# Three-stage gated long convolution, layer normalisation and SwiGLU feed-forward layer

A Trainium2 kernel in raw Bass, and a series of changes to it. Each change is traced through the code, then its result is given.

Each of the five queues has its own instruction stream inside one block, and semaphores placed by hand order them. The first part projects the input and runs twelve convolution units (three filters by four channel groups): the tensor engine forms local Toeplitz products, oscillator states and readouts, the vector engine multiplies and gathers, the scalar engine splits and evacuates, and GpSimd applies the gates. The second part walks sixteen tiles of 128 positions by four batches: residual add on GpSimd, a first normalisation, a gated feed-forward on the tensor engine, a second sum, a second normalisation and a store. Two-deep and three-deep buffers in SBUF carry tiles between engines, and PSUM banks and SBUF bytes of the first part are used again by the second. The last tile is finished in two halves so that its first store can start early.

## The inputs

The reference program's inputs, by name, type and shape:

~~~text
L0_attn_X: float32 [4, 2048, 256]
L0_attn_Wp: float32 [256, 1024]
L0_attn_bp: float32 [1024]
L0_attn_Wf: float32 [256, 768]
L0_attn_bf: float32 [768]
L0_ffn_w_gate: int32 [768, 256]
L0_ffn_w_up: int32 [768, 256]
L0_ffn_w_down: int32 [256, 768]
~~~

## The kernel

This version passes the check below. Parts that the changes do not touch are left out, as marked.

~~~python
from contextlib import ExitStack
import numpy as np
import concourse.bass as bass
from concourse import mybir
F32 = mybir.dt.float32
F16 = mybir.dt.float16
I32 = mybir.dt.int32
F32R = mybir.dt.float32r
ALU = mybir.AluOpType
ACT = mybir.ActivationFunctionType
P = 128
NB, T, D = 4, 2048, 256
NS = 3
NA = T // P
NG, CG = 4, 64
W = NB * CG
KEEP = 47
NF = P // 2
NU = NS * NG
NE = NA - 1
NQ, CQ = 8, 8
QW = CQ * NB
NSUB, CS = 4, 16
NPAIR = NA // 2
NGATE = NPAIR + 1
TSLOT = 3
XTS = 3
XSS = 4
PBK = 4
KT = D // P
NL = 2 * P
HID = 768
HM = HID // P
NTOK = NB * P
NSEG = 8
EPS = 1e-5
XS = 2.0 ** 10
HS = 2.0 ** -2
QS = 1.0 / 127.0
def program(nc, XT, X, WP, BP, WF, BFC, BFR, POSR, CM, CB, EF, EI, ONES, IDENT, WGT, WUT, WDT, OUT):
    fscr_ap = nc.dram_tensor("filter_rows", [NS * D, NL * 2], F16).ap()
    gate_ap = nc.dram_tensor("gates", [NS, NA, P, NG * W], F32).ap()
    with ExitStack() as ctx:
        def sb(name, shape, dt=F32, scope=ctx):
            return scope.enter_context(nc.sbuf_tensor(name, shape, dt))
        def sem(name):
            return ctx.enter_context(nc.semaphore(name))
        def turned(i):
            return i % 2
        def taps(m):
            return slice(0, P) if turned(m // 2) else slice(P - 1, NL - 1)
        bank = [ctx.enter_context(nc.psum_tensor(f"bank{i}", [P, 512], F32)) for i in range(8)]
# ... lines 53 to 67 left out
        with ExitStack() as ffn:
# ... lines 69 to 72 left out
            zz = sb("zz", [P, NB, D], F32, ffn)
            oo = sb("oo", [P, 2, NB, D], F32, ffn)
        ef = sb("ef", [P, NA, 2, P], F16)
        ei = sb("ei", [P, 2, T])
# ... lines 77 to 80 left out
        with ExitStack() as ffn:
# ... lines 82 to 86 left out
            xl = sb("xl", [P, 2, KT, NTOK], F16, ffn)
            x1 = sb("x1", [P, 2, NB, D], F32, ffn)
            x1n = sb("x1n", [P, 3, NB, D], F32, ffn)
        xs = sb("xs", [P, XSS, 2, KT, P], F32R)
# ... lines 91 to 95 left out
        wf = sb("wf", [P, 2, NS * D])
        st0 = sb("st0", [P, 2, NG, W])
        yh0 = sb("yh0", [P, NA, W], F16)
        yl0 = sb("yl0", [P, NA, W], F16)
        toep = sb("toep", [P, TSLOT, CS, 2 * P], F16)
        yh1 = sb("yh1", [P, NA, W], F16)
        yl1 = sb("yl1", [P, NA, W], F16)
        with nc.sbuf_tensor("wps", [P, 2, KT, (NS + 1) * D], F32R) as wps:
            pass
        gate = sb("gate", [P, NA, W])
        yh, yl = (yh0, yh1), (yl0, yl1)
        junk = yl1[:, 0:NA // NSEG]
        zl = x1[:, 0]
        wg = wq[:, 0].rearrange("p (k h) -> p k h", k=KT)
        wu = wq[:, 1].rearrange("p (k h) -> p k h", k=KT)
        wd = wq[:, 2].rearrange("p (k h) -> p k h", k=HM)
        wp = toep[:, 0].rearrange("p c l -> p (c l)").bitcast(F32).rearrange("p (k e) -> p k e", k=KT)
        st = (st0, toep[:, 2].rearrange("p c l -> p (c l)").bitcast(F32).rearrange("p (s g w) -> p s g w", s=2, g=NG))
        frow = yl0[:].rearrange("p a w -> p (a w)")[:, 0:NS * D // P * NL * 2].rearrange("p (m l h) -> p m l h", h=2, l=NL)
        ftmp = yh1[:].rearrange("p a w -> p (a w)").bitcast(F32)[:, 0:NS * D]
        b_state, b_out, b_y, b_norm = bank[1], bank[4:6], bank[6], bank[7]
        b_proj = bank[2:6]
        b_t, b_g, b_u, b_d = (bank[0], bank[6]), (bank[7], bank[2]), (bank[3], bank[1]), (bank[4], bank[5])
        s_wf = sem("s_wf")
        wp_in = [sem(f"wp_in{k}") for k in range(3)]
# ... lines 121 to 160 left out
        w_in = [sem(f"w_in{k}") for k in range(4)]
        w_cast = sem("w_cast")
        xr_in = [sem(f"xr_in{k}") for k in range(2)]
        x1_ready = sem("x1_ready")
# ... lines 165 to 168 left out
        root_ready = sem("root_ready")
        rstd = sem("rstd")
        const_ready = sem("const_ready")
        x1n_ready = sem("x1n_ready")
        tr_done = sem("tr_done")
        xh_ready = sem("xh_ready")
        xl_ready = sem("xl_ready")
        g_done = sem("g_done")
        u_done = sem("u_done")
        sg_ready = sem("sg_ready")
        hf_ready = sem("hf_ready")
        hh_ready = sem("hh_ready")
        hl_ready = sem("hl_ready")
        hl_last = sem("hl_last")
        oo_last = sem("oo_last")
        d_done = sem("d_done")
        zz_ready = sem("zz_ready")
        oo_ready = sem("oo_ready")
        out_done = [sem(f"out_done{k}") for k in range(2)]
        xview = X.rearrange("b (a t) d -> t a b d", t=P)
        oview = OUT.rearrange("b (a t) d -> t a b d", t=P)
        w_src = [w[:, h * n:(h + 1) * n] for w, n in ((WGT, 1), (WUT, 1), (WDT, HM // 2)) for h in range(2)]
        NT = NA * NB
        c_bank = (bank[6], bank[7], bank[1])
        def scale(u):
            return scl[:, u % 3:u % 3 + 1].bitcast(F32)
        def unscale(u):
            return iscl[:, u % 3:u % 3 + 1].bitcast(F32)
        def slot(s):
            return (s - NSUB) % TSLOT
        def b_toep(u, q):
            return bank[2] if u and q % 2 else bank[0]
        def loads(s):
            return 16 * ((s - NSUB - 1) // TSLOT + 1)
        def staged(m):
            return 16 * (m // 2 + 1)
        def add_x(eng, k):
            eng.tensor_tensor(x1[:, k % 2].rearrange("p b (g c) -> p b g c", g=NG),
                              y[:, :, k, :].rearrange("p g (c b) -> p b g c", b=NB),
                              xr[:, k % 2].rearrange("p b (g c) -> p b g c", g=NG), ALU.add).then_inc(x1_ready, 1)
        def count1(k):
            return 3 if k == 0 else k * 2 + 2
        def count2(k):
            return k * 2 + 3 if k + 2 < NA else NA + k
        with nc.Block() as block:
            @block.sync
            def _(sp):
                def load_x(m):
                    sp.dma_start(xt[:, m % XTS], XT[:, :, m % NA]).then_inc(xt_in[m % XTS], 16)
                def load_filter(s):
                    u, j = s // NSUB, s % NSUB
                    i, g = u // NG, u % NG
                    src = bass.AP(tensor=fscr_ap.tensor, offset=(i * D + g * CG + j * CS) * (2 * NL),
                                  ap=[[2, P], [2 * NL, CS], [1, 2 * P]])
                    sp.dma_start(toep[:, slot(s)], src).then_inc(toep_in[slot(s)], 16)
                def load_piece(q):
                    src = bass.AP(tensor=fscr_ap.tensor, offset=q * CQ * (2 * NL), ap=[[2, P], [2 * NL, CQ], [1, 2 * P]])
                    sp.dma_start(toep[:, 0, q % 2 * CQ:(q % 2 + 1) * CQ], src).then_inc(piece_in[q % 2], 16)
                def load_gate(u, q):
                    sp.dma_start(gate[:, 4 * q:4 * q + 4], gate_ap[u // NG, 4 * q:4 * q + 4, :, u % NG * W:(u % NG + 1) * W]
                                 .rearrange("a p w -> p a w")).then_inc(gate_in[q], 16)
                def load_rows(k):
                    sp.dma_start(xr[:, k % 2], xview[:, k]).then_inc(xr_in[k % 2], 16)
                def load_weights(e):
                    sp.dma_start(wi[:, e % 4].rearrange("p (k h) -> p k h", k=w_src[e].shape[1]), w_src[e]).then_inc(
                        w_in[e % 4], 16)
# ... lines 235 to 243 left out
                for m in range(2 * NA):
# ... lines 245 to 267 left out
                    if p == 0:
                        sp.dma_start(gate_ap[1, a], st[m % 2][:, 0].rearrange("p g w -> p (g w)")).then_inc(g_out[m % 2], 16)
                    else:
                        for s in range(2):
                            sp.dma_start(gate_ap[2 * s, a], st[m % 2][:, s].rearrange("p g w -> p (g w)")).then_inc(g_out[m % 2], 16)
# ... lines 273 to 280 left out
                for u in range(NU):
# ... lines 282 to 287 left out
                    for j in range(4):
                        s = NSUB * (u + 1) + j
                        if s + TSLOT < NU * NSUB:
                            sp.wait_ge(toep_done, 2 * s + 2)
                            load_filter(s + TSLOT)
                        if u < NU - 1:
                            if u < NU - NG:
                                sp.wait_ge(sq_done, NG * NSEG + u * NSEG + 2 * j + 2)
                            else:
                                sp.wait_ge(gated, u * NGATE + 2 * j + 3)
                            load_gate(u + 1, j)
                def store(k):
                    sp.wait_ge(oo_ready, k * NB + NB + 1)
                    sp.dma_start(oview[:, k], oo[:, k % 2]).then_inc(out_done[k % 2], 16)
                def store_half(k, h):
                    sp.wait_ge(oo_ready, k * NB + h + 3)
                    if h:
                        sp.wait_ge(oo_last, 1)
                    sp.dma_start(oview[:, k, 2 * h:2 * h + 2], oo[:, k % 2, 2 * h:2 * h + 2]).then_inc(out_done[k % 2], 16)
                for e in range(4, 6):
                    sp.wait_ge(w_cast, e - 3)
                    load_weights(e)
                for k in range(3):
                    sp.wait_ge(x1_ready, k + 1)
                    load_rows(k + 2)
                for k in range(NA):
                    if k + 5 < NA:
                        sp.wait_ge(x1_ready, k + 4)
                        load_rows(k + 5)
                    if k < NA - 1:
                        store(k)
                store_half(NA - 1, 0)
                store_half(NA - 1, 1)
                sp.wait_ge(out_done[0], NA // 2 * 16)
                sp.wait_ge(out_done[1], NA // 2 * 16 + 16)
            @block.tensor
            def _(pe):
# ... lines 325 to 337 left out
                def state(u, k):
                    n = u * NE + k
                    e0 = k if turned(u // NG) else NA - 1 - k
                    if k == 0:
                        pe.wait_ge(yl_ready, NQ * (u + 1))
                    if n >= 1:
                        pe.wait_ge(mult_done, n)
                    for q, (e, v) in enumerate(((0, yh), (0, yl), (1, yh))):
                        mm = pe.matmul(b_state[:, 0:W], ef[:, e0, e, :], v[u % 2][:, k, :],
                                       start=(k == 0 and q == 0), stop=(k == NE - 1 and q == 2), skip_group_check=True)
                    mm.then_inc(st_done, 1)
                def toeplitz(u, q, part):
                    m = u * NQ + q
                    s = u * NSUB + q // 2
                    if part == 0:
# ... lines 353 to 359 left out
                        if m >= 1:
                            pe.wait_ge(toep_out, m if m <= NQ else m - 1)
                    for c in range(part * CQ // 2, (part + 1) * CQ // 2):
                        lag = toep[:, slot(s) if u else 0, q % 2 * CQ + c, :].rearrange("p (t h) -> p h t", h=2)
# ... lines 364 to 370 left out
                def norm(u):
                    pe.wait_ge(sq_done, NG * NSEG if u < NG else NG * NSEG + (u - NG + 1) * NSEG)
                    pe.matmul(b_norm[:, 0:NSEG], ones[:], nrm[:, u % NG, :],
                              start=True, stop=True).then_inc(norm_done, 1)
                def readout(u, a):
                    n = u * NE + a - 1
                    m = u * NPAIR + (a - 1) // 2
                    e0 = NA - 1 - a if turned(u // NG) else a
                    half = (a - 1) % 2
                    if half == 0 and m >= 2:
                        pe.wait_ge(z_done, m - 1)
                    pe.wait_ge(mult_done, n + 1)
                    for h in range(2):
                        mm = pe.matmul(b_out[m % 2][:, half * W:(half + 1) * W], ei[:, h, e0 * P:(e0 + 1) * P],
                                       prod[:, n % 3, h, :], start=(h == 0), stop=(h == 1))
                    mm.then_inc(r_done, 1)
                def transposes(k):
                    pe.wait_ge(x1n_ready, k * NB + NB)
                    if k >= 1:
                        pe.wait_ge(xl_ready, k * KT)
                    for t in range(KT):
                        for b in range(NB):
                            mm = pe.transpose(b_t[t][:, b * P:(b + 1) * P], x1n[:, k % 3, b, t * P:(t + 1) * P], ident[:])
                        mm.then_inc(tr_done, 1)
                def ffn_up(k, m, wt, dst):
                    pe.wait_ge(xh_ready, k * KT + KT)
                    pe.wait_ge(xl_ready, k * KT + KT)
                    for t in range(KT):
                        for v in (xh, xl):
                            mm = pe.matmul(dst[:, :], wt[:, t, m * P:(m + 1) * P], v[:, k % 2, t, :],
                                           start=(t == 0 and v is xh), stop=(t == KT - 1 and v is xl))
                    return mm
                def gate_part(k, m):
                    if m >= 2 or k >= 1:
                        pe.wait_ge(sg_ready, k * HM + m - 1)
                    ffn_up(k, m, wg, b_g[m % 2]).then_inc(g_done, 1)
                def up_part(k, m):
                    if m >= 2 or k >= 1:
                        pe.wait_ge(hf_ready, k * HM + m - 1)
                    ffn_up(k, m, wu, b_u[m % 2]).then_inc(u_done, 1)
                def down(k):
                    pe.wait_ge(hh_ready, k * HM + HM)
                    pe.wait_ge(hl_ready, k * HM + HM)
                    pe.wait_ge(zz_ready, k * 2 + 1)
                    for b in range(NB):
                        for m in range(HM):
                            for h in (hh, hl):
                                mm = pe.matmul(b_d[b // 2][:, (b % 2) * D:(b % 2 + 1) * D],
                                               h[:, k % 2, m, b * P:(b + 1) * P], wd[:, m, :],
                                               start=(m == 0 and h is hh), stop=(m == HM - 1 and h is hl))
                        if b % 2:
                            mm.then_inc(d_done, 1)
# ... lines 423 to 460 left out
                for n in range(NT):
# ... lines 462 to 464 left out
                    if n == 8:
                        pe.wait_ge(norm_sum, 1)
                        norm(1)
                    if n % 6 == 4 and 1 <= n // 6 <= NQ:
                        toeplitz(0, n // 6 - 1, 0)
                        toeplitz(0, n // 6 - 1, 1)
                for u in range(NU + 1):
                    for k in range(NA):
                        if k == 0 and 1 <= u < NU:
                            toeplitz(u, NQ - 1, 1)
                        if u + 1 < NU:
                            if k % 2:
                                toeplitz(u + 1, k // 2, 0)
                            elif k:
                                toeplitz(u + 1, k // 2 - 1, 1)
                        if k == 1 and u + 2 < NU:
                            pe.wait_ge(norm_sum, u + 2)
                            norm(u + 2)
                        if k == 10 and u == NU - 1:
                            pe.wait_ge(id_in, 16)
                            pe.wait_ge(toep_out, NU * NQ)
                            transposes(0)
                        if u < NU and k < NE:
                            state(u, k)
                        if k >= 2 and u < NU:
                            readout(u, k - 1)
                        if k == 14 and u == NU - 1:
                            pe.wait_ge(w_cast, 6)
                            pe.wait_ge(norm_sum, NU)
                            gate_part(0, 0)
                        if k == NA - 1 and u == NU - 1:
                            up_part(0, 0)
                            gate_part(0, 1)
                            pe.wait_ge(mult_done, NU * NE)
                            up_part(0, 1)
                        if k == 0 and u >= 1:
                            readout(u - 1, NA - 1)
                for k in range(NA):
                    for m in range(HM):
                        if m >= 2 or k >= 1:
                            gate_part(k, m)
                            up_part(k, m)
                        if m == 1:
# ... lines 508 to 515 left out
            def _(act):
                def split(n):
                    m, b = n // NB, n % NB
                    if m == 0:
                        act.wait_ge(x0_in[b], 16)
                    elif b == 0:
                        act.wait_ge(xt_in[m % XTS], (m // XTS + (m % XTS > 0)) * 16)
                    if n >= XSS:
                        act.wait_ge(proj_done, n - XSS + 1)
                    src = xt[:, m % XTS][:, :, b, ::-1] if n < NT else xt[:, m % XTS][:, :, b, :]
                    nc.scalar.activation(xs[:, n % XSS, 0], src, ACT.Copy).then_inc(x_hi, 1)
                def weights(ks, cols):
                    nc.scalar.activation(wps[:, 0, ks, cols], wp[:, ks, cols], ACT.Copy).then_inc(wp_hi, 1)
                def first_squares(s):
                    act.wait_ge(proj_used, NB * (2 * s + 2))
                    for g in range(NG):
                        if NG * s + g:
                            act.wait_ge(sq_done, NG * s + g)
                        nc.scalar.activation(junk, y[:, g, 2 * s:2 * s + 2, :], ACT.Square,
                                             accum_out=nrm[:, g, s:s + 1]).then_inc(sq_done, 1)
                def high(u, q):
                    if q == 0:
                        act.wait_ge(scale_ready, u + 1)
                        if u >= 2:
                            act.wait_ge(st_done, (u - 1) * NE)
                    if u * NQ + q >= 1:
                        act.wait_ge(yl_ready, u * NQ + q)
# ... lines 543 to 547 left out
                def evacuate(u, q):
                    m = u * NQ + q
                    act.wait_ge(toep_done, m + 1)
                    nc.scalar.activation(
                        y[:, u % NG, :, q * QW:(q + 1) * QW].rearrange("p a (c b) -> p c a b", b=NB),
                        b_toep(u, q)[:, :].rearrange("p (c a b) -> p c a b", c=CQ, b=NB), ACT.Copy,
                        scale=unscale(u)).then_inc(toep_out, 1)
                def square(u, s):
                    act.wait_ge(gated, u * NGATE + s + 2)
                    nc.scalar.activation(gate[:, 2 * s:2 * s + 2], y[:, u % NG, 2 * s:2 * s + 2], ACT.Square,
                                         accum_out=nrm[:, u % NG, s:s + 1]).then_inc(sq_done, 1)
                def cast(e):
                    act.wait_ge(w_in[e % 4], (e // 4 + 1) * 16)
                    nc.scalar.activation(wq[:, e // 2, e % 2 * HID:(e % 2 + 1) * HID], wi[:, e % 4], ACT.Copy).then_inc(
                        w_cast, 1)
                def split_x(k):
                    act.wait_ge(tr_done, k * KT + KT)
                    for t in range(KT):
                        nc.scalar.activation(xh[:, k % 2, t, :], b_t[t][:, :], ACT.Copy, scale=XS).then_inc(xh_ready, 1)
                def silu(k, m):
                    act.wait_ge(g_done, k * HM + m + 1)
                    if m >= 3 or k >= 1:
                        act.wait_ge(hf_ready, k * HM + m - 2)
                    nc.scalar.activation(sg[:, m % 3, :], b_g[m % 2][:, :], ACT.Silu, scale=QS / XS).then_inc(sg_ready, 1)
                def high_h(k, m):
                    act.wait_ge(hf_ready, k * HM + m + 1)
                    nc.scalar.activation(hh[:, k % 2, m, :], hf[:, m % 3, :], ACT.Copy).then_inc(hh_ready, 1)
                def normalise(dst, src, slot, b, done):
                    nc.scalar.activation(dst[:, b, :], src[:, b, :], ACT.Identity, bias=nb[:, slot, b:b + 1],
                                         scale=rs[:, slot, b:b + 1]).then_inc(done, 1)
                def norm1(k, parts):
                    act.wait_ge(rstd, k + 1 if k < 2 else count1(k - 2))
                    for b in parts:
                        normalise(x1n[:, k % 3], x1[:, k % 2], 0, b, x1n_ready)
                def norm2(k):
                    if k >= 2:
                        act.wait_ge(out_done[k % 2], k // 2 * 16)
                    act.wait_ge(rstd, count2(k + 1))
                    for b in range(NB):
                        normalise(oo[:, k % 2], zz, 1, b, oo_ready)
# ... lines 588 to 660 left out
                    high_h(k, 1)
                    silu(k, 2)
                    if k + 2 < NA and k >= 1:
                        act.wait_ge(zz_ready, k * 2 + 1)
                    for m in range(3, HM):
                        silu(k, m)
                        high_h(k, m - 1)
                        if m < HM - 1 and k + 2 < NA:
                            norm1(k + 2, range(2 * m - 6, 2 * m - 4))
                    high_h(k, HM - 1)
                    if k >= 1:
                        norm2(k - 1)
                act.wait_ge(out_done[1], (NA // 2 - 1) * 16)
                for h in range(2):
                    act.wait_ge(rstd, 2 * NA + h)
                    normalise(oo[:, 1], zl, 0, 2 * h, oo_ready)
                    if h == 0:
                        normalise(oo[:, 1], zl, 0, 1, oo_ready)
            @block.vector
            def _(dve):
                def weights(ks, cols, count):
                    dve.wait_ge(wp_hi, count)
                    nc.vector.tensor_tensor(wps[:, 1, ks, cols], wp[:, ks, cols], wps[:, 0, ks, cols].bitcast(F32),
                                            ALU.subtract).then_inc(wp_lo, 1)
                def collect(n):
                    p, m, b = n // NT, n // NB, n % NB
                    s, a = m % 2, m % NA
                    src = b_proj[n % PBK]
                    if b == 0 and m >= 2:
                        dve.wait_ge(g_out[s], staged(m - 2) if m - 2 < NA else NA // 2 * 16 + ((m - 2 - NA) // 2 + 1) * 32)
                    dve.wait_ge(proj_done, n + 1)
                    if p == 0:
                        nc.vector.tensor_tensor(
                            y[:, :, a, :].rearrange("p g (c b) -> p g c b", b=NB)[:, :, :, b],
                            src[:, 0:D].rearrange("p (g c) -> p g c", g=NG),
                            bp[:, 0:D].rearrange("p (g c) -> p g c", g=NG), ALU.add)
                        nc.vector.tensor_tensor(
                            st[s][:, 0].rearrange("p g (c b) -> p (g c) b", b=NB)[:, :, b],
                            src[:, D:2 * D], bp[:, D:2 * D], ALU.add).then_inc(proj_used, 1)
                    else:
                        nc.vector.tensor_tensor(
                            st[s].rearrange("p s g (c b) -> p (s g c) b", b=NB)[:, :, b],
                            src[:, :], bp[:, 2 * D:4 * D], ALU.add).then_inc(proj_used, 1)
                def factors(u):
                    dve.wait_ge(norm_done, u + 1)
                    nc.vector.tensor_reduce(total[:], b_norm[:, 0:NSEG], mybir.AxisListType.X,
                                            ALU.add).then_inc(norm_sum, 1)
                    dve.wait_ge(norm_sum, u + 1)
                    nc.vector.tensor_scalar(ebits[:], total[:].bitcast(I32), 24, None,
                                            ALU.logical_shift_right).then_inc(ebits_ready, 1)
# ... lines 711 to 714 left out
                    nc.vector.tensor_scalar(iscl[:, k:k + 1], ebits[:], float(1 << 23), float(55 << 23),
                                            ALU.mult, ALU.add).then_inc(scale_ready, 1)
                def multiply(u, k):
                    n = u * NE + k
                    dve.wait_ge(st_done, n + 1)
                    if n >= 3:
                        dve.wait_ge(r_done, n - 2)
                    nc.vector.tensor_tensor(
                        prod[:, n % 3].rearrange("p r (c b) -> p r c b", b=NB),
                        b_state[:, 0:W].rearrange("p (c b) -> p c b", b=NB).unsqueeze(1).broadcast_to([P, 2, CG, NB]),
                        wfx[:, u].unsqueeze(3).broadcast_to([P, 2, CG, NB]), ALU.mult).then_inc(mult_done, 1)
                def coefficients(i):
                    dve.wait_ge(c_done, i + 1)
                    if i == 0:
                        dve.wait_ge(s_cm, 48)
                    for r in range(2):
                        sign = r == 1 and turned(i)
                        nc.vector.scalar_tensor_tensor(
# ... lines 733 to 735 left out
                            in1=c_bank[i][:, r * D:(r + 1) * D].rearrange("p (g c) -> p g c", c=CG),
                            op0=ALU.mult, op1=ALU.subtract if sign else ALU.add).then_inc(wfx_ready, 1)
                def gather(u, j):
                    m = u * NPAIR + j
                    a, count = 1 + 2 * j, 2 if j < NPAIR - 1 else 1
                    if j == 0:
                        dve.wait_ge(toep_out, NQ * (u + 1))
                    dve.wait_ge(r_done, u * NE + a - 1 + count)
                    nc.vector.scalar_tensor_tensor(
                        out=y[:, u % NG, a:a + count, :],
                        in0=b_out[m % 2][:, 0:count * W].rearrange("p (a w) -> p a w", w=W), scalar=unscale(u),
                        in1=y[:, u % NG, a:a + count, :], op0=ALU.mult, op1=ALU.add).then_inc(z_done, 1)
                def low(u, q):
                    dve.wait_ge(yh_ready, u * NQ + q + 1)
                    cols = slice(q * QW, (q + 1) * QW)
                    dve.wait_ge(ys_ready, u * NQ + q + 1)
                    nc.vector.tensor_tensor(
                        yl[u % 2][:, :, cols], b_y[:, :].rearrange("p (a w) -> p a w", w=QW),
                        yh[u % 2][:, :, cols], ALU.subtract).then_inc(yl_ready, 1)
                def row_stats(src, slot, count):
                    for b in range(NB):
                        last = nc.vector.bn_stats(bst[:, slot, b, :], src[:, b, :])
                    last.then_inc(stats, 1)
                    dve.wait_ge(stats, count)
                    if count >= 2:
                        dve.wait_ge(rstd, count - 1 if count < 5 or count >= 2 * NA - 2 else count - 2)
                    nc.vector.memset(tick[:, 0:1], 0.0)
                    for b in range(NB):
                        last = nc.vector.bn_aggr(mv[:, slot, b, :], bst[:, slot, b, :])
                    last.then_inc(mean_ready, 1)
                def stats1(k, count):
                    dve.wait_ge(x1_ready, k + 1)
                    row_stats(x1[:, k % 2], 0, count)
                def low_x(k):
                    for t in range(KT):
                        dve.wait_ge(xh_ready, k * KT + t + 1)
                        nc.vector.scalar_tensor_tensor(out=xl[:, k % 2, t, :], in0=b_t[t][:, :], scalar=XS,
                                                       in1=xh[:, k % 2, t, :], op0=ALU.mult,
                                                       op1=ALU.subtract).then_inc(xl_ready, 1)
                def product(k, m):
                    dve.wait_ge(u_done, k * HM + m + 1)
                    dve.wait_ge(sg_ready, k * HM + m + 1)
                    if m >= 3 or k >= 1:
                        dve.wait_ge(hl_ready, k * HM + m - 2)
                    nc.vector.scalar_tensor_tensor(out=hf[:, m % 3, :], in0=b_u[m % 2][:, :], scalar=HS * QS / XS,
                                                   in1=sg[:, m % 3, :], op0=ALU.mult, op1=ALU.mult).then_inc(hf_ready, 1)
                def sum2_half(k, h):
                    dve.wait_ge(d_done, k * 2 + h + 1)
                    nc.vector.scalar_tensor_tensor(
                        out=(zz if k < NA - 1 else zl)[:, 2 * h:2 * h + 2, :], in0=b_d[h][:, :].rearrange("p (b c) -> p b c", b=2),
                        scalar=QS / HS, in1=x1n[:, k % 3, 2 * h:2 * h + 2, :], op0=ALU.mult,
                        op1=ALU.add).then_inc(zz_ready, 1)
                def sum2(k):
                    dve.wait_ge(oo_ready, k * NB + 1)
                    for h in range(2):
                        sum2_half(k, h)
                def stats2(k, count):
                    dve.wait_ge(zz_ready, k * 2 + 2 + 1)
                    row_stats(zz, 1, count)
                nc.vector.memset(minus[:], -1.0)
                nc.vector.memset(epst[:], EPS)
                nc.vector.memset(mhalf[:], -0.5).then_inc(const_ready, 1)
                dve.sem_inc(zz_ready, 1)
                dve.sem_inc(oo_ready, 1)
                for m in range(0, 6, 4):
                    nc.vector.memset(frow[:, m:m + 2, 0:P - 1, :], 0.0)
                    nc.vector.memset(frow[:, m:m + 2, NL - 1:NL, :], 0.0)
                nc.vector.memset(frow[:, 2:4, P:NL, :], 0.0).then_inc(f_zero, 1)
                weights(slice(0, 1), slice(0, 512), 1)
                weights(slice(1, 2), slice(0, 512), 2)
                dve.wait_ge(bp_in, 16)
                for n in range(NT):
                    if n == 6:
                        weights(slice(0, 2), slice(512, 1024), 3)
                    collect(n)
                    if n == 5:
                        dve.wait_ge(s_wf, 48)
                        for m in range(6):
                            dve.wait_ge(f_done, m // 3 * 3 + 3)
                            nc.vector.tensor_scalar(ftmp[:, m * P:(m + 1) * P], bank[m // 3][:, m % 3 * P:(m % 3 + 1) * P],
                                                    bfc[:, m:m + 1], None, ALU.add).then_inc(f_tmp, 1)
                    if n == 7:
                        for m in range(6):
# ... lines 819 to 830 left out
                    if n % 6 == 2 and 1 <= n // 6 <= NQ:
                        low(0, n // 6 - 1)
                dve.wait_ge(x_lo, 2 * NT)
                dve.wait_ge(wfx_ready, 2 * NS)
                for u in range(NU + 1):
                    for k in range(NA):
                        if k == 2 and u + 2 < NU:
                            factors(u + 2)
                        if k <= 1 and u >= 1:
                            gather(u - 1, NPAIR - 2 + k)
                        if k >= 5 and k % 2 and u < NU:
                            gather(u, (k - 5) // 2)
                        if k % 2 == 0 and u + 1 < NU:
                            low(u + 1, k // 2)
                        if u < NU and k < NE:
                            multiply(u, k)
                        if u == NU - 1:
                            if k in (5, 10):
                                stats1(k // 5 - 1, k // 5)
                            if k == 12:
                                low_x(0)
                for k in range(NA):
                    product(k, 0)
                    product(k, 1)
                    if k + 1 < NA:
                        low_x(k + 1)
                    if k + 2 < NA:
                        stats1(k + 2, count1(k))
                    if k >= 1:
                        sum2(k - 1)
                    product(k, 2)
                    product(k, 3)
                    if 1 <= k < NA - 1:
                        stats2(k - 1, count2(k))
                    product(k, 4)
                    product(k, 5)
                k = NA - 1
                dve.wait_ge(hh_ready, k * HM + HM)
                nc.vector.tensor_tensor(hl[:, k % 2, HM - 1, :], hf[:, (HM - 1) % 3, :], hh[:, k % 2, HM - 1, :],
                                        ALU.subtract).then_inc(hl_last, 1)
                stats2(k - 1, count2(k))
                for h in range(2):
                    sum2_half(k, h)
                    dve.wait_ge(zz_ready, k * 2 + h + 2)
                    for b in (2 * h, 2 * h + 1):
                        last = nc.vector.bn_stats(bst[:, 0, b, :], zl[:, b, :])
                    last.then_inc(stats, 1)
                    dve.wait_ge(stats, 2 * NA + h)
                    nc.vector.memset(tick[:, 0:1], 0.0)
                    for b in (2 * h, 2 * h + 1):
                        last = nc.vector.bn_aggr(mv[:, 0, b, :], bst[:, 0, b, :])
                    last.then_inc(mean_ready, 1)
                dve.wait_ge(rstd, 2 * NA + 1)
                dve.wait_ge(out_done[1], (NA // 2 - 1) * 16)
                nc.vector.tensor_scalar(oo[:, 1, NB - 1, :], zl[:, NB - 1, :], rs[:, 0, NB - 1:NB], nb[:, 0, NB - 1:NB],
                                        ALU.mult, ALU.add).then_inc(oo_last, 1)
            @block.gpsimd
            def _(pool):
                def apply(u, j):
                    a, count = (0, 1) if j == 0 else (2 * j - 1, 2 if j < NPAIR else 1)
                    if j == 0:
                        pool.wait_ge(toep_out, NQ * (u + 1))
                    else:
                        pool.wait_ge(z_done, u * NPAIR + j)
                    if j % 2 == 0 and j < NPAIR:
                        pool.wait_ge(gate_in[j // 2], (u + 1) * 16)
                    nc.gpsimd.tensor_tensor(y[:, u % NG, a:a + count, :], y[:, u % NG, a:a + count, :],
                                            gate[:, a:a + count, :], ALU.mult).then_inc(gated, 1)
                def add(k):
                    pool.wait_ge(xr_in[k % 2], (k // 2 + 1) * 16)
                    add_x(nc.gpsimd, k)
                def root(slot, count, rows=slice(0, NB)):
                    pool.wait_ge(mean_ready, count)
                    nc.gpsimd.tensor_tensor(rs[:, slot, rows], mv[:, slot, rows, 1], epst[:, rows], ALU.add).then_inc(var_ready, 1)
                    nc.gpsimd.tensor_tensor(nb[:, slot, rows], mv[:, slot, rows, 0], minus[:, rows], ALU.mult).then_inc(neg_ready, 1)
                    pool.wait_ge(var_ready, count)
                    nc.gpsimd.tensor_tensor(rs[:, slot, rows], rs[:, slot, rows], mhalf[:, rows], ALU.pow).then_inc(root_ready, 1)
                    pool.wait_ge(root_ready, count)
                    pool.wait_ge(neg_ready, count)
                    nc.gpsimd.tensor_tensor(nb[:, slot, rows], nb[:, slot, rows], rs[:, slot, rows], ALU.mult).then_inc(rstd, 1)
                def low_h(k, m):
                    pool.wait_ge(hh_ready, k * HM + m + 1)
                    nc.gpsimd.tensor_tensor(hl[:, k % 2, m, :], hf[:, m % 3, :], hh[:, k % 2, m, :],
                                            ALU.subtract).then_inc(hl_ready, 1)
                pool.wait_ge(const_ready, 1)
                for n in range(2 * NT):
                    m, b = n // NB, n % NB
                    src = xt[:, m % XTS][:, :, b, ::-1] if n < NT else xt[:, m % XTS][:, :, b, :]
                    pool.wait_ge(x_hi, n + 1)
                    nc.gpsimd.tensor_tensor(xs[:, n % XSS, 1], src, xs[:, n % XSS, 0].bitcast(F32),
                                            ALU.subtract).then_inc(x_lo, 1)
                for u in range(NU + 1):
                    for k in range(NA):
# ... lines 924 to 929 left out
                        if u == NU - 1 and k in (2, 7):
                            t = k // 5
                            pool.wait_ge(gated, u * NGATE + (t + 1) // 2 + 1)
                            add(t)
                        if u == NU - 1 and k in (6, 11):
                            root(0, k // 5)
                pool.wait_ge(gated, NU * NGATE)
                pool.wait_ge(x1n_ready, NB)
                add(2)
                for k in range(NA):
                    low_h(k, 0)
                    low_h(k, 1)
                    if k + 2 < NA:
                        pool.wait_ge(x1n_ready, k * NB + 2 * NB)
                        root(0, count1(k))
                    if k + 3 < NA:
                        add(k + 3)
                    low_h(k, 2)
                    low_h(k, 3)
                    if 1 <= k < NA - 1:
                        pool.wait_ge(oo_ready, (k - 1) * NB + 1)
                        root(1, count2(k))
                    low_h(k, 4)
                    if k < NA - 1:
                        low_h(k, 5)
                pool.wait_ge(oo_ready, (NA - 2) * NB + 1)
                root(1, count2(NA - 1))
                root(0, 2 * NA, slice(0, 2))
                root(0, 2 * NA + 1, slice(2, 4))
def tables():
    k = np.arange(P)
    period = np.power(np.float32(10000.0), (2 * k).astype(np.float32) / np.float32(D)).astype(np.float32)
    t = np.arange(T)
    lag_angle = (t[:P, None].astype(np.float32) / period[None, :]).astype(np.float32).astype(np.float64)
    posr = np.stack([np.sin(lag_angle).T, np.cos(lag_angle).T], 1).astype(np.float32)
    rate = 1 / period.astype(np.float64)
    n = NF - KEEP
    even, cheb = (2 * np.arange(n)[::-1] + 1) / (2 * n - 1), np.cos(np.pi * (2 * np.arange(n) + 1) / (4 * n))
    rate_new = np.concatenate([rate[:KEEP], 0.93 * rate[KEEP - 1] * (0.7 * even + 0.3 * cheb / cheb[0])])
    old, new = np.outer(t, rate), np.outer(t, rate_new)
    span = np.concatenate([np.cos(new), np.sin(new)], 1)
    given = np.concatenate([np.sin(old), np.cos(old), np.ones((T, 1))], 1)
    mix = np.linalg.lstsq(span, given, rcond=None)[0]
    mc, ms = mix[:NF], mix[NF:]
    both = np.stack([np.concatenate([mc, mc]), np.concatenate([ms, ms])], 0)
    cm = both[:, :, :2 * P].reshape(2, P, 2, P).transpose(3, 2, 0, 1).astype(np.float32)
    cb = np.stack([both[0, :, -1], both[1, :, -1], both[0, :, -1], -both[1, :, -1]], 1).astype(np.float32)
    angle = np.outer(t - (T - 1) / 2, rate_new)
    sin, cos = np.sin(angle), np.cos(angle)
    osc = np.concatenate([cos, sin], 1)
    high = osc.astype(np.float16)
    low = (osc - high.astype(np.float64)).astype(np.float16)
    ef = np.stack([high, low], 0).reshape(2, NA, P, P).transpose(2, 1, 0, 3)
    ei = np.stack([np.concatenate([cos, -sin], 1).T, np.concatenate([sin, cos], 1).T], 1).astype(np.float32)
    return np.stack([posr, posr[:, :, ::-1]], 1), cm, cb, np.ascontiguousarray(ef), ei
def kernel(L0_attn_X, L0_attn_Wp, L0_attn_bp, L0_attn_Wf, L0_attn_bf, L0_ffn_w_gate, L0_ffn_w_up, L0_ffn_w_down):
    import concourse.bacc as bacc
    from concourse.bass_utils import run_bass_kernel_spmd
    X = np.asarray(L0_attn_X)
# ... lines 989 to 1008 left out
    for name, a in arrays.items():
        ins[f"in_{name}"] = np.ascontiguousarray(a)
        args.append(nc.dram_tensor(f"in_{name}", a.shape, mybir.dt.from_np(a.dtype), kind="ExternalInput").ap())
    args.append(nc.dram_tensor("out_x", [NB, T, D], F32, kind="ExternalOutput").ap())
# ... lines 1013 to 1016 left out
~~~

## The check

Each version is built for the chip and then run in the instruction-level simulator with its race detector on. The run must end, and the outputs must be finite and agree with the reference within bounds. A version can fail by a data race (a PSUM bank conflict among them), a semaphore race, a deadlock, NaN or inf, wrong values, a read of memory that it has not written, or a refusal by the build. The simulator fills memory that was never written with NaN and refuses most reads of bytes that still belong to an earlier tile.

## Change 1, to the kernel above

~~~diff
--- before.py
+++ after.py
@@ -105,7 +105,6 @@
         gate = sb("gate", [P, NA, W])
         yh, yl = (yh0, yh1), (yl0, yl1)
         junk = yl1[:, 0:NA // NSEG]
-        zl = x1[:, 0]
         wg = wq[:, 0].rearrange("p (k h) -> p k h", k=KT)
         wu = wq[:, 1].rearrange("p (k h) -> p k h", k=KT)
         wd = wq[:, 2].rearrange("p (k h) -> p k h", k=HM)
@@ -673,9 +672,9 @@
                 act.wait_ge(out_done[1], (NA // 2 - 1) * 16)
                 for h in range(2):
                     act.wait_ge(rstd, 2 * NA + h)
-                    normalise(oo[:, 1], zl, 0, 2 * h, oo_ready)
+                    normalise(oo[:, 1], zz, 1, 2 * h, oo_ready)
                     if h == 0:
-                        normalise(oo[:, 1], zl, 0, 1, oo_ready)
+                        normalise(oo[:, 1], zz, 1, 1, oo_ready)
             @block.vector
             def _(dve):
                 def weights(ks, cols, count):
@@ -782,7 +781,7 @@
                 def sum2_half(k, h):
                     dve.wait_ge(d_done, k * 2 + h + 1)
                     nc.vector.scalar_tensor_tensor(
-                        out=(zz if k < NA - 1 else zl)[:, 2 * h:2 * h + 2, :], in0=b_d[h][:, :].rearrange("p (b c) -> p b c", b=2),
+                        out=zz[:, 2 * h:2 * h + 2, :], in0=b_d[h][:, :].rearrange("p (b c) -> p b c", b=2),
                         scalar=QS / HS, in1=x1n[:, k % 3, 2 * h:2 * h + 2, :], op0=ALU.mult,
                         op1=ALU.add).then_inc(zz_ready, 1)
                 def sum2(k):
@@ -869,20 +868,23 @@
                 nc.vector.tensor_tensor(hl[:, k % 2, HM - 1, :], hf[:, (HM - 1) % 3, :], hh[:, k % 2, HM - 1, :],
                                         ALU.subtract).then_inc(hl_last, 1)
                 stats2(k - 1, count2(k))
+                dve.wait_ge(oo_ready, k * NB + 1)
                 for h in range(2):
                     sum2_half(k, h)
                     dve.wait_ge(zz_ready, k * 2 + h + 2)
                     for b in (2 * h, 2 * h + 1):
-                        last = nc.vector.bn_stats(bst[:, 0, b, :], zl[:, b, :])
+                        last = nc.vector.bn_stats(bst[:, 1, b, :], zz[:, b, :])
                     last.then_inc(stats, 1)
                     dve.wait_ge(stats, 2 * NA + h)
+                    if h == 0:
+                        dve.wait_ge(rstd, 2 * NA - 1)
                     nc.vector.memset(tick[:, 0:1], 0.0)
                     for b in (2 * h, 2 * h + 1):
-                        last = nc.vector.bn_aggr(mv[:, 0, b, :], bst[:, 0, b, :])
+                        last = nc.vector.bn_aggr(mv[:, 1, b, :], bst[:, 1, b, :])
                     last.then_inc(mean_ready, 1)
                 dve.wait_ge(rstd, 2 * NA + 1)
                 dve.wait_ge(out_done[1], (NA // 2 - 1) * 16)
-                nc.vector.tensor_scalar(oo[:, 1, NB - 1, :], zl[:, NB - 1, :], rs[:, 0, NB - 1:NB], nb[:, 0, NB - 1:NB],
+                nc.vector.tensor_scalar(oo[:, 1, NB - 1, :], zz[:, NB - 1, :], rs[:, 1, NB - 1:NB], nb[:, 1, NB - 1:NB],
                                         ALU.mult, ALU.add).then_inc(oo_last, 1)
             @block.gpsimd
             def _(pool):
@@ -954,8 +956,9 @@
                         low_h(k, 5)
                 pool.wait_ge(oo_ready, (NA - 2) * NB + 1)
                 root(1, count2(NA - 1))
-                root(0, 2 * NA, slice(0, 2))
-                root(0, 2 * NA + 1, slice(2, 4))
+                pool.wait_ge(oo_ready, (NA - 1) * NB + 1)
+                root(1, 2 * NA, slice(0, 2))
+                root(1, 2 * NA + 1, slice(2, 4))
 def tables():
     k = np.arange(P)
     period = np.power(np.float32(10000.0), (2 * k).astype(np.float32) / np.float32(D)).astype(np.float32)
~~~

The last tile's sum and statistics move from `zl` and slot 0 to `zz` and slot 1, with added waits on `oo_ready` and `rstd`. Two things are to be checked: whether `norm2(NA - 2)` has finished reading `zz`, `rs` and `nb` before `sum2_half` and `root` rewrite them, and whether `root(1, count2(NA - 1))` has finished reading `mv` slot 1 before `bn_aggr` rewrites it.

`norm2(14)` closes the scalar engine's tile loop, and each of its four `normalise` calls adds one to `oo_ready`. The vector engine's `sem_inc` gives 1 and fifteen `norm2` calls give 60, so 61 stands for all of them complete. `dve.wait_ge(oo_ready, k * NB + 1)` asks for 15 * 4 + 1 = 61 before `sum2_half` writes `zz`, and the new `pool.wait_ge` asks for the same 61 before `root` rewrites `rs` and `nb`. The tail `normalise` calls cannot fill the count early, because they wait for `rstd` at 32, which that `root` raises.

`count2(NA - 1)` is 31. That `root` reads `mv` in two instructions, counted by `var_ready` and `neg_ready`, and its last instruction, behind both at 31, raises `rstd` to 31. `dve.wait_ge(rstd, 2 * NA - 1)` asks for 31 ahead of `bn_aggr`.

`stats2(14, 31)` raises `mean_ready` to 31 ahead of the new waits, so no circle forms. The second half touches rows 2 and 3 only, apart from rows 0 and 1 then in use.

Verdict: it passes the check.

Result: the version passed the check.

## Change 2, to the kernel above

~~~diff
--- before.py
+++ after.py
@@ -869,6 +869,7 @@
                 nc.vector.tensor_tensor(hl[:, k % 2, HM - 1, :], hf[:, (HM - 1) % 3, :], hh[:, k % 2, HM - 1, :],
                                         ALU.subtract).then_inc(hl_last, 1)
                 stats2(k - 1, count2(k))
+                dve.wait_ge(oo_ready, k * NB + 1)
                 for h in range(2):
                     sum2_half(k, h)
                     dve.wait_ge(zz_ready, k * 2 + h + 2)
~~~

The vector engine now waits for `oo_ready` to reach `k * NB + 1`, with `k = NA - 1`, before the last tile's `sum2_half` calls. Two things are to be checked: whether `norm2(NA - 2)` brings `oo_ready` to that count without any instruction behind the wait, and whether `root(1, count2(NA - 1))` can finish while the vector engine stands at it.

`dve.sem_inc(oo_ready, 1)` gives 1 and each `norm2` adds 4, so `norm2(14)` takes `oo_ready` from 57 to 61, and the new wait asks for 15 * 4 + 1 = 61. `norm2(14)` waits for `out_done[0]` at 112, given by the seven stores of the even tiles 0 to 12, and for `rstd` at 31. Ahead of it on the scalar queue, `high_h(15, 5)` needs `product(15, 5)`, issued before the new wait. Behind that wait the vector engine raises `zz_ready`, `stats` and `mean_ready` beyond 31, and `oo_last`; `norm2(14)` asks for none of these.

`root(1, count2(NA - 1))` has count 31. It stands behind `oo_ready` at 57, which `norm2(13)` completes, and waits for `mean_ready` at 31. `stats2(14, 31)` gives that in front of the new wait, itself asking, besides the vector engine's own `zz_ready` and `stats`, only for `rstd` at 30 from the previous `root`. The other waits inside are on GpSimd's own counters, so `rstd` reaches 31, then `oo_ready` 61.

`root(0, 2 * NA, ...)` and the tail `normalise` calls, which need work behind the wait, come later on their queues.

Verdict: it passes the check.

Result: the version passed the check.

## Change 3, on top of change 1

~~~diff
--- before.py
+++ after.py
@@ -179,7 +179,6 @@
         hh_ready = sem("hh_ready")
         hl_ready = sem("hl_ready")
         hl_last = sem("hl_last")
-        oo_last = sem("oo_last")
         d_done = sem("d_done")
         zz_ready = sem("zz_ready")
         oo_ready = sem("oo_ready")
@@ -299,9 +298,7 @@
                     sp.wait_ge(oo_ready, k * NB + NB + 1)
                     sp.dma_start(oview[:, k], oo[:, k % 2]).then_inc(out_done[k % 2], 16)
                 def store_half(k, h):
-                    sp.wait_ge(oo_ready, k * NB + h + 3)
-                    if h:
-                        sp.wait_ge(oo_last, 1)
+                    sp.wait_ge(oo_ready, k * NB + 2 * h + 3)
                     sp.dma_start(oview[:, k, 2 * h:2 * h + 2], oo[:, k % 2, 2 * h:2 * h + 2]).then_inc(out_done[k % 2], 16)
                 for e in range(4, 6):
                     sp.wait_ge(w_cast, e - 3)
@@ -483,14 +480,14 @@
                             pe.wait_ge(id_in, 16)
                             pe.wait_ge(toep_out, NU * NQ)
                             transposes(0)
+                        if k == 14 and u == NU - 1:
+                            pe.wait_ge(w_cast, 6)
+                            pe.wait_ge(norm_sum, NU)
+                            gate_part(0, 0)
                         if u < NU and k < NE:
                             state(u, k)
                         if k >= 2 and u < NU:
                             readout(u, k - 1)
-                        if k == 14 and u == NU - 1:
-                            pe.wait_ge(w_cast, 6)
-                            pe.wait_ge(norm_sum, NU)
-                            gate_part(0, 0)
                         if k == NA - 1 and u == NU - 1:
                             up_part(0, 0)
                             gate_part(0, 1)
@@ -669,7 +666,6 @@
                     high_h(k, HM - 1)
                     if k >= 1:
                         norm2(k - 1)
-                act.wait_ge(out_done[1], (NA // 2 - 1) * 16)
                 for h in range(2):
                     act.wait_ge(rstd, 2 * NA + h)
                     normalise(oo[:, 1], zz, 1, 2 * h, oo_ready)
@@ -839,10 +835,10 @@
                             gather(u - 1, NPAIR - 2 + k)
                         if k >= 5 and k % 2 and u < NU:
                             gather(u, (k - 5) // 2)
+                        if u < NU and k < NE:
+                            multiply(u, k)
                         if k % 2 == 0 and u + 1 < NU:
                             low(u + 1, k // 2)
-                        if u < NU and k < NE:
-                            multiply(u, k)
                         if u == NU - 1:
                             if k in (5, 10):
                                 stats1(k // 5 - 1, k // 5)
@@ -883,9 +879,8 @@
                         last = nc.vector.bn_aggr(mv[:, 1, b, :], bst[:, 1, b, :])
                     last.then_inc(mean_ready, 1)
                 dve.wait_ge(rstd, 2 * NA + 1)
-                dve.wait_ge(out_done[1], (NA // 2 - 1) * 16)
                 nc.vector.tensor_scalar(oo[:, 1, NB - 1, :], zz[:, NB - 1, :], rs[:, 1, NB - 1:NB], nb[:, 1, NB - 1:NB],
-                                        ALU.mult, ALU.add).then_inc(oo_last, 1)
+                                        ALU.mult, ALU.add).then_inc(oo_ready, 1)
             @block.gpsimd
             def _(pool):
                 def apply(u, j):
~~~

The change folds `oo_last` into `oo_ready`, drops both `out_done[1]` waits before the last writes to `oo[:, 1]`, and reorders `gate_part(0, 0)` and `multiply`. Two things are to be checked: whether `oo_ready` at `store_half`'s first threshold always means rows 0 and 1 are written, and whether the store of tile `NA - 3` has finished reading `oo[:, 1]` before those writes.

After `norm2(14)`, `oo_ready` is 61. The scalar engine adds rows 0 and 1 behind `rstd` at 32 and row 2 behind 33; the vector engine now adds row 3 behind 33. The first threshold is 63, which rows 0 and 3 can fill while row 1 is unwritten: a fault.

`store(13)` reads `oo[:, 1]` and brings `out_done[1]` to 112. `norm2(13)` asks it for 96, `norm2(14)` asks `out_done[0]`, and nothing ahead of the tail writes asks `out_done[1]` for 112: a second fault.

Both lie in the last tile's tail; an earlier one sits in pass u = 11, k = 14. `state(11, 14)` is the last reader of `ef`, which is allocated once the first `ffn` scope has closed, on the bytes of that scope's feed-forward scratch. `sg` is declared in lines left out; if it lies in that scope, its first write must come after this read. Matmuls complete in program order (the Trainium skill, "TensorE: Matmul & The Clock Gate"). Now `gate_part(0, 0)` precedes `state(11, 14)`, so `g_done` at 1 vouches only for states through k = 13. `silu(0, 0)` waits for that count and writes `sg`, while `state(11, 14)`, waiting for `mult_done` at 179, has yet to read `ef`.

Verdict: it fails with a data race.

Result: the version failed with a data race.

~~~text
RaceCondition: Single-core race (core 0)
READ(ef) without proper synchronization with prior op WRITE(sg) which is Activation instruction #550, but this READ is only synchronized with Activation instructions through #545.
Prior Instruction I-8866 : ACT Activation wait:S[g_done]>=1 out=[dt.float32@sg_set:[[1536, 128], [1, 512]]] in=[dt.float32@bank7_set:[[512, 128], [1, 512]], 0, 0.000007689468503937008, 0] func=ActivationFunctionType.Silu  update:S[sg_ready]++1
Current Instruction I-5490 :  PE Matmult wait:S[mult_done]>=179 out=[dt.float32@bank1_set:[[512, 128], [1, 256]]] in=[dt.float16@yh1_set+3584:[[4096, 128], [1, 256]], dt.float16@ef_set+256:[[4096, 128], [1, 128]]] start_tensor_calc=False stop_tensor_calc=False tile_size=(128, 128) tile_position=(0, 0) 
~~~
